# A change to a kernel

A Trainium2 kernel in Tile for eight cores. Each change is traced through the code before it is run; then its result is given, and at the end why.

## The inputs

From the reference program:

~~~python
kernel_name = 'mk_adj_preln_d4_adj_r2_2ba728'
~~~

The reference program's inputs, by name, type and shape, before any split over the cores:

~~~text
x: bfloat16 [4096, 128]
adj: bfloat16 [4096, 4096]
L0_gnn_W_in: bfloat16 [128, 128]
L0_gnn_W_out: bfloat16 [128, 128]
L1_gnn_W: bfloat16 [128, 128]
L1_gnn_b: bfloat16 [128]
L2_gnn_W: bfloat16 [128, 128]
L2_gnn_b: bfloat16 [128]
L3_gnn_W: bfloat16 [128, 128]
L3_gnn_b: bfloat16 [128]
~~~

## The kernel

This version passes the check below.

~~~python
from concourse import mybir
from concourse.masks import make_identity
BF = mybir.dt.bfloat16
F32 = mybir.dt.float32
ACT = mybir.ActivationFunctionType
ALU = mybir.AluOpType
EPS = 1e-5
NC_ = 8
T = 4
def input_shard_spec():
    rows = ("core_a", "core_b", "hbm")
    return {"adj": (rows, None), "x": (rows, None)}
def kernel(tc, ins, outs):
    nc = tc.nc
    out = outs[0]
    groups = [list(range(NC_))]
    with (
        tc.sbuf_pool(name="sb", bufs=1) as sb,
        tc.sbuf_pool(name="wk", bufs=4) as wk,
        tc.psum_pool(name="ps", bufs=2) as ps,
        tc.psum_pool(name="pz", bufs=1) as pz,
        tc.manual_schedule(
            engines={
                mybir.EngineType.PE, mybir.EngineType.SP, mybir.EngineType.Pool,
                mybir.EngineType.DVE, mybir.EngineType.Activation,
            }
        ),
    ):
        tab = sb.tile([128, 1], F32, name="tab")
        nc.vector.memset(tab[:], 0.0)
        nc.scalar.activation(tab[:], tab[:], ACT.Silu)
        x_bf = sb.tile([128, T, 128], BF, name="x_bf")
        nc.sync.dma_start(
            out=x_bf[:].rearrange("p (h s) f -> p h s f", h=2),
            in_=ins["x"][:, :].rearrange("(h p s) f -> p h s f", h=2, s=2),
        )
        w0 = sb.tile([128, 256], BF, name="w0")
        nc.scalar.dma_start(out=w0[:, 0:128], in_=ins["L0_gnn_W_in"][:, :])
        nc.scalar.dma_start(out=w0[:, 128:256], in_=ins["L0_gnn_W_out"][:, :])
        a = []
        for h in range(2):
            for cg in range(2):
                tiles = []
                for t in range(T):
                    t_ = sb.tile([128, 4, 256], BF, name=f"a{h}{cg}_{t}")
                    nc.sync.dma_start(
                        out=t_[:],
                        in_=ins["adj"][:, :].rearrange(
                            "(i p s) (c h j) -> i s h p c j", i=2, s=2, c=NC_, h=2
                        )[t // 2, t % 2, h, :, 4 * cg : 4 * cg + 4, :],
                    )
                    tiles.append(t_)
                a.append(tiles)
        w = []
        for l in (1, 2, 3):
            t_ = sb.tile([128, 128], BF, name=f"w{l}")
            nc.sync.dma_start(out=t_[:], in_=ins[f"L{l}_gnn_W"][:, :])
            w.append(t_)
        brow = sb.tile([128, 128], BF, name="brow")
        nc.gpsimd.memset(brow[:], 0.0)
        nc.sync.dma_start(out=brow[0:1, :], in_=ins["L1_gnn_b"][:].unsqueeze(0))
        bb = sb.tile([128, 3, 128], BF, name="bb")
        for k, l in enumerate((1, 2, 3)):
            nc.sync.dma_start(out=bb[:, k, :], in_=ins[f"L{l}_gnn_b"][:].unsqueeze(0).broadcast_to([128, 128]))
        warm = sb.tile([128, 512], BF, name="warm")
        nc.vector.memset(warm[:], 0.0)
        wps = pz.tile([128, 512], F32, name="wps", tag="z3")
        for k in range(8):
            nc.tensor.matmul(wps[:], warm[:, 0:128], warm[:], start=True, stop=True)
        idf = sb.tile([128, 128], F32, name="idf")
        make_identity(nc, idf[:])
        idb = sb.tile([128, 128], BF, name="idb")
        nc.vector.tensor_copy(idb[:], idf[:])
        e0 = sb.tile([128, 128], BF, name="e0")
        nc.vector.memset(e0[:], 0.0)
        nc.vector.memset(e0[0:1, :], 1.0)
        epsc = sb.tile([128, 1], F32, name="epsc")
        nc.vector.memset(epsc[:], EPS)
        mhalf = sb.tile([128, T], F32, name="mhalf")
        nc.vector.memset(mhalf[:], -0.5)
        xh = [sb.tile([128, 2, 128], F32, name=f"x{h}") for h in range(2)]
        xt = [xh[t // 2][:, t % 2, :] for t in range(T)]
        degp1_all = sb.tile([128, T], F32, name="degp1")
        degp1 = [degp1_all[:, t : t + 1] for t in range(T)]
        at_g = [sb.tile([128, 4, 512, 2], BF, name=f"at{g}") for g in range(4)]
        def at(c, jq, iq):
            return at_g[2 * (jq // 2) + c // 4][:, c % 4, iq * 128 : (iq + 1) * 128, jq % 2]
        def rstd(var, n, name, dp1=None):
            ve = wk.tile([128, n], F32, name=name + "v")
            if dp1 is None:
                nc.vector.tensor_scalar(ve[:], var, EPS, None, ALU.add)
            else:
                nc.vector.scalar_tensor_tensor(ve[:], var, EPS, dp1, ALU.add, ALU.mult)
            rs = wk.tile([128, n], F32, name=name)
            nc.gpsimd.tensor_tensor(rs[:], ve[:], mhalf[:, 0:n], ALU.pow)
            return rs
        def layernorm(src, dst, dp1=None):
            st = wk.tile([128, 6], F32, name="st")
            nc.vector.bn_stats(st[:], src)
            mv = wk.tile([128, 2], F32, name="mv")
            nc.vector.bn_aggr(mv[:], st[:])
            rs = rstd(mv[:, 1:2], 1, "rs", dp1)
            tmp = wk.tile([128, 128], F32, name="lt")
            nc.vector.tensor_scalar(tmp[:], src, mv[:, 0:1], 0.0, ALU.subtract, ALU.max)
            nc.gpsimd.tensor_scalar(dst[:], tmp[:], rs[:], 1.0, ALU.mult, ALU.mult)
        def transposes(g, t):
            a32 = a[g][t][:].rearrange("p c j -> p (c j)").bitcast(F32).rearrange("p (c q) -> p c q", c=4)
            tr = ps.tile([128, 4, 128], F32, name="tr", tag="tr")
            for c in range(4):
                nc.tensor.transpose(tr[:, c, :], a32[:, c, :], idf[:])
            at32 = at_g[g][:].rearrange("p c i v -> p (c i v)").bitcast(F32).rearrange("p (c i) -> p c i", c=4)
            nc.vector.tensor_copy(at32[:, :, t * 128 : (t + 1) * 128], tr[:])
        gi = sb.tile([128, T, 130], BF, name="gi")
        go = [sb.tile([128, 2, 130], BF, name=f"go{k}") for k in range(2)]
        for t_ in [gi] + go:
            nc.vector.memset(t_[:, :, 128:130], 1.0)
        st0 = sb.tile([128, T, 6], F32, name="st0")
        mv0 = sb.tile([128, T, 2], F32, name="mv0")
        for k in range(T):
            nc.vector.bn_stats(st0[:, k, :], x_bf[:, k, :])
        for k in range(T):
            nc.vector.bn_aggr(mv0[:, k, :], st0[:, k, :])
        rs0 = rstd(mv0[:, :, 1], T, "rs0")
        h0 = sb.tile([128, T, 128], BF, name="h0")
        for k in range(T):
            nc.vector.tensor_scalar(h0[:, k, :], x_bf[:, k, :], mv0[:, k, 0:1], 0.0, ALU.subtract, ALU.max)
        h0t_ps = pz.tile([128, T, 128], BF, name="h0t_ps", tag="z0")
        for t in range(T):
            nc.tensor.transpose(h0t_ps[:, t, :], h0[:, t, :], idb[:])
        h0t = [sb.tile([128, 2, 128], BF, name=f"h0t{k}") for k in range(2)]
        nc.scalar.copy(h0t[0][:], h0t_ps[:, 0:2, :])
        nc.vector.tensor_copy(h0t[1][:], h0t_ps[:, 2:4, :])
        go_ps = pz.tile([128, T, 128], F32, name="go_ps", tag="z1")
        gi_ps = pz.tile([128, T, 128], F32, name="gi_ps", tag="z2")
        def times_w0(g_ps, lo):
            for t in range(T):
                nc.tensor.matmul(
                    g_ps[:, t, :], h0t[t // 2][:, t % 2, :], w0[:, lo : lo + 128], start=True, stop=True
                )
        times_w0(go_ps, 128)
        for t in range(2):
            nc.scalar.activation(go[0][:, t, 0:128], go_ps[:, t, :], ACT.Copy, scale=rs0[:, t : t + 1])
        nc.vector.tensor_tensor(
            go[1][:, :, 0:128], go_ps[:, 2:4, :], rs0[:, 2:4].unsqueeze(2).broadcast_to([128, 2, 128]), ALU.mult
        )
        transposes(0, 0)
        times_w0(gi_ps, 0)
        for t in range(T):
            nc.scalar.activation(gi[:, t, 0:128], gi_ps[:, t, :], ACT.Copy, scale=rs0[:, t : t + 1])
        for t in range(T):
            nc.gpsimd.tensor_copy(xt[t], x_bf[:, t, :])
        gall = sb.tile([128, NC_, T, 130], BF, name="gall")
        pmsg = [sb.tile([128, NC_, 2, 130], BF, name=f"pmsg{h}") for h in range(2)]
        pall = [sb.tile([128, NC_, 2, 130], BF, name=f"pall{h}") for h in range(2)]
        hall = [[sb.tile([128, NC_, 128], BF, name=f"h{l}_{t}") for t in range(T)] for l in range(4)]
        hown = [[sb.tile([128, 128], BF, name=f"o{l}_{t}") for t in range(T)] for l in range(4)]
        fin = [sb.tile([128, NC_, 2, 128], BF, name=f"fin{h}") for h in range(2)]
        fown = [[sb.tile([128, 128], BF, name=f"fo{t}") for t in range(T)]][0]
        for h in range(2):
            nc.gpsimd.memset(pmsg[h][:, :, :, 129:130], 0.0)
        shared = [gall[:], pall[0][:], pall[1][:], fin[0][:], fin[1][:]] + [t_[:] for l in hall for t_ in l]
        with tc.collective(replica_groups=groups, shared_outs=shared, sems=23) as cc:
            sems = list(cc.sems)
            def gather(dst, src):
                s = sems.pop()
                inc = cc.remote_dma_broadcast_einops(dst, src, remote_sem=s, repeat="R p f -> S p R f")
                cc.wait_inc(s, inc, acquire=[dst])
            def exchange(dst, src):
                s = sems.pop()
                d, r = (t_[:].rearrange("p c a b -> p c (a b)") for t_ in (dst, src))
                inc = cc.remote_dma_broadcast_einops(d, r, remote_sem=s, rearrange="R P S F -> S P R F")
                cc.wait_inc(s, inc, acquire=[dst[:]])
            gather(gall[:].rearrange("p c t f -> p c (t f)"), gi[:].rearrange("p t f -> p (t f)"))
            acc = [pz.tile([128, 129], F32, name=f"acc{t}", tag=f"z{t}") for t in range(T)]
            def partials(g, k):
                h, c = g // 2, 4 * (g % 2) + k
                a4 = [t_[:, k].rearrange("p (q s) -> p q s", s=2) for t_ in a[g]]
                pp = ps.tile([128, 2, 129], F32, name="pp", tag="pp")
                for s in range(2):
                    for t in range(T):
                        nc.tensor.matmul(
                            pp[:, s, :], a4[t][:, :, s], go[t // 2][:, t % 2, 0:129], start=(t == 0), stop=(t == T - 1)
                        )
                nc.scalar.copy(pmsg[h][:, c, :, 0:129], pp[:])
                if c == NC_ - 1:
                    exchange(pall[h], pmsg[h])
            def a_gi(t, halfway=None):
                n = 0
                for jh in range(2):
                    for c in range(NC_):
                        for v in range(2):
                            jq = 2 * jh + v
                            nc.tensor.matmul(
                                acc[t][:], at(c, jq, t), gall[:, c, jq, 0:129], start=(n == 0), stop=(n == 31)
                            )
                            n += 1
                    if jh == 0 and halfway is not None:
                        halfway()
            def inv_deg(col, n, name):
                dg = wk.tile([128, n], F32, name=name + "g")
                nc.vector.tensor_copy(dg[:], col)
                dm = wk.tile([128, n], F32, name=name + "m")
                nc.vector.scalar_tensor_tensor(dm[:], dg[:], 0.0, dg[:], ALU.is_le, ALU.max)
                r = wk.tile([128, n], F32, name=name + "r")
                nc.vector.reciprocal(r[:], dm[:])
                return r, dg
            def col_part_0():
                for t in range(2):
                    sm = wk.tile([128, 130], F32, name="sm")
                    nc.vector.tensor_reduce(
                        sm[:], pall[0][:, :, t, :].rearrange("p r f -> p f r"), mybir.AxisListType.X, ALU.add
                    )
                    rc, _ = inv_deg(sm[:, 128:129], 1, "ce")
                    nc.vector.scalar_tensor_tensor(xt[t], sm[:, 0:128], rc[:], xt[t], ALU.mult, ALU.add)
            def col_part(h):
                sps = ps.tile([128, 2, 130], F32, name="sps", tag="tr")
                for r in range(NC_):
                    nc.tensor.matmul(
                        sps[:].rearrange("p t f -> p (t f)"), idb[:], pall[h][:, r, :, :].rearrange("p t f -> p (t f)"),
                        start=(r == 0), stop=(r == NC_ - 1),
                    )
                rc, _ = inv_deg(sps[:, :, 128], 2, "cd")
                for k in range(2):
                    t = 2 * h + k
                    nc.vector.scalar_tensor_tensor(
                        xt[t], sps[:, k, 0:128], rc[:, k : k + 1], xt[t], ALU.mult, ALU.add
                    )
            def row_part(t):
                rr, dg = inv_deg(acc[t][:, 128:129], 1, "rd")
                nc.vector.scalar_tensor_tensor(xt[t], acc[t][:, 0:128], rr[:], xt[t], ALU.mult, ALU.add)
                layernorm(xt[t], hown[0][t])
                gather(hall[0][t][:], hown[0][t][:])
                nc.vector.tensor_scalar(degp1[t], dg[:], 1.0, None, ALU.add)
            order = [(g, k) for g in range(4) for k in range(4)]
            for n in range(16):
                if n < 15:
                    transposes(*order[n + 1])
                partials(*order[n])
                if n == 13:
                    col_part_0()
            a_gi(0)
            row_part(0)
            a_gi(1)
            row_part(1)
            a_gi(2, lambda: col_part(1))
            row_part(2)
            a_gi(3)
            row_part(3)
            pending = []
            def tick():
                for p in list(pending):
                    p[0] -= 1
                    if p[0] <= 0:
                        pending.remove(p)
                        p[1]()
            def flush():
                while pending:
                    pending.sort(key=lambda p: p[0])
                    pending.pop(0)[1]()
            def start_steps(steps):
                for after, emit in steps:
                    if after == 0:
                        emit()
                    else:
                        pending.append([after, emit])
            def layer(l, blocks, own, finish):
                z, left = {}, {iq: T for iq in range(T)}
                for jq, iqs in blocks:
                    for iq in iqs:
                        if iq not in z:
                            z[iq] = pz.tile([128, 128], F32, name=f"z{iq}", tag=f"z{iq}")
                        left[iq] -= 1
                    for c in range(NC_):
                        for iq in iqs:
                            nc.tensor.matmul(
                                z[iq][:], hall[l][jq][:, c, :], at(c, jq, iq),
                                start=(left[iq] == T - 1 and c == 0),
                                stop=(left[iq] == 0 and c == NC_ - 1 and not own),
                            )
                            tick()
                    for iq in iqs:
                        if left[iq] == 0:
                            if own:
                                nc.tensor.matmul(z[iq][:], hown[l][iq][:], idb[:], start=False, stop=True)
                            start_steps(finish(iq, z[iq]))
            def norm_and_gather(l, iq):
                layernorm(xt[iq], hown[l][iq], degp1[iq])
                gather(hall[l][iq][:], hown[l][iq][:])
            def z_copy(z):
                zt = wk.tile([128, 128], BF, name="zt")
                nc.scalar.copy(zt[:], z[:])
                return zt
            def times_w(zt, k, iq, bias=False):
                zw = ps.tile([128, 128], F32, name="zw", tag=("tr", "pp")[iq % 2])
                if bias:
                    nc.tensor.matmul(zw[:], e0[:], brow[:], start=True, stop=False)
                nc.tensor.matmul(zw[:], zt[:], w[k][:], start=not bias, stop=True)
                return zw
            def tiles(iq, *names):
                return [wk.tile([128, 128], F32, name=n) for n in names]
            def norm_steps(t0, iq, l):
                st = wk.tile([128, 6], F32, name="st")
                mv = wk.tile([128, 2], F32, name="mv")
                ve = wk.tile([128, 1], F32, name="ve")
                rs = wk.tile([128, 1], F32, name="rs")
                tmp = wk.tile([128, 128], F32, name="lt")
                dst = hown[l][iq]
                def var_rstd():
                    nc.vector.scalar_tensor_tensor(ve[:], mv[:, 1:2], EPS, degp1[iq], ALU.add, ALU.mult)
                    nc.gpsimd.tensor_tensor(rs[:], ve[:], mhalf[:, 0:1], ALU.pow)
                def last():
                    nc.gpsimd.tensor_scalar(dst[:], tmp[:], rs[:], 1.0, ALU.mult, ALU.mult)
                    gather(hall[l][iq][:], dst[:])
                return [
                    (t0, lambda: nc.vector.bn_stats(st[:], xt[iq])),
                    (t0 + 5, lambda: nc.vector.bn_aggr(mv[:], st[:])),
                    (t0 + 8, var_rstd),
                    (t0 + 9, lambda: nc.vector.tensor_scalar(
                        tmp[:], xt[iq], mv[:, 0:1], 0.0, ALU.subtract, ALU.max)),
                    (t0 + 13, last),
                ]
            def norm_sqrt_steps(t0, iq, l):
                st = wk.tile([128, 6], F32, name="st")
                mv = wk.tile([128, 2], F32, name="mv")
                sd = wk.tile([128, 1], F32, name="sd")
                rs = wk.tile([128, 1], F32, name="rs")
                tmp = wk.tile([128, 128], F32, name="lt")
                dst = hown[l][iq]
                def root():
                    nc.scalar.activation(sd[:], mv[:, 1:2], ACT.Sqrt, bias=epsc[:], scale=1.0)
                    nc.vector.tensor_scalar(tmp[:], xt[iq], mv[:, 0:1], 0.0, ALU.subtract, ALU.max)
                def last():
                    nc.vector.tensor_scalar(dst[:], tmp[:], rs[:], dis[:, iq : iq + 1], ALU.mult, ALU.mult)
                    gather(hall[l][iq][:], dst[:])
                return [
                    (t0, lambda: nc.vector.bn_stats(st[:], xt[iq])),
                    (t0 + 5, lambda: nc.vector.bn_aggr(mv[:], st[:])),
                    (t0 + 8, root),
                    (t0 + 13, lambda: nc.vector.reciprocal(rs[:], sd[:])),
                    (t0 + 16, last),
                ]
            def w_steps(z, k, iq, bias=False):
                zt = wk.tile([128, 128], BF, name="zt")
                zw = ps.tile([128, 128], F32, name="zw", tag=("tr", "pp")[iq % 2])
                def mm():
                    if bias:
                        nc.tensor.matmul(zw[:], e0[:], brow[:], start=True, stop=False)
                    nc.tensor.matmul(zw[:], zt[:], w[k][:], start=not bias, stop=True)
                return zw, [(0, lambda: nc.scalar.copy(zt[:], z[:])), (8, mm)]
            def gcn_steps(zw, k, iq, dst):
                (y,) = tiles(iq, "y")
                return [
                    (9, lambda: nc.vector.scalar_tensor_tensor(
                        y[:], zw[:], dis[:, iq : iq + 1], bb[:, k, :], ALU.mult, ALU.add)),
                    (15, lambda: nc.vector.scalar_tensor_tensor(dst, y[:], 0.0, xt[iq], ALU.max, ALU.add)),
                ]
            def fin_1a(iq, z):
                zw, steps = w_steps(z, 0, iq)
                (zb,) = tiles(iq, "zb")
                def act():
                    nc.scalar.activation(hown[1][iq][:], zb[:], ACT.Silu)
                    gather(hall[1][iq][:], hown[1][iq][:])
                return steps + [
                    (9, lambda: nc.vector.tensor_tensor(zb[:], zw[:], bb[:, 0, :], ALU.add)),
                    (13, act),
                ]
            def fin_1b(iq, z):
                zw, steps = w_steps(z, 0, iq, bias=True)
                (sl,) = tiles(iq, "sl")
                def act():
                    nc.scalar.activation(sl[:], zw[:], ACT.Silu)
                    if iq == T - 1:
                        nc.scalar.activation(tab[:], epsc[:], ACT.Sqrt)
                return steps + [
                    (10, act),
                    (14, lambda: nc.vector.tensor_tensor(xt[iq], xt[iq], sl[:], ALU.add)),
                ] + norm_steps(19, iq, 2)
            def fin_2(iq, z):
                zw, steps = w_steps(z, 1, iq)
                return steps + gcn_steps(zw, 1, iq, xt[iq]) + norm_sqrt_steps(20, iq, 3)
            out_v = out[:, :].rearrange("(c h q s) f -> h q c s f", c=NC_, h=2, s=2)
            def fin_3(iq, z):
                zw, steps = w_steps(z, 2, iq)
                def send():
                    gather(fin[iq // 2][:, :, iq % 2, :], fown[iq][:])
                    if iq % 2 == 1:
                        nc.sync.dma_start(out=out_v[iq // 2], in_=fin[iq // 2][:])
                return steps + gcn_steps(zw, 2, iq, fown[iq][:]) + [(16, send)]
            ALL = (0, 1, 2, 3)
            layer(
                0,
                [(0, (0, 1)), (1, (0, 1)), (0, (2,)), (1, (2,)), (2, (0, 1)), (0, (3,)), (3, (0,)), (3, (1,)),
                 (2, (2,)), (3, (2,)), (1, (3,)), (2, (3,)), (3, (3,))],
                False, fin_1a,
            )
            dis = sb.tile([128, T], F32, name="dis")
            nc.gpsimd.tensor_tensor(dis[:], degp1_all[:], mhalf[:], ALU.pow)
            layer(
                1,
                [(0, (0, 1)), (1, (0, 1)), (2, (0, 1)), (3, (0,)), (3, (1,))]
                + [(jq, (iq,)) for iq in (2, 3) for jq in ALL],
                False, fin_1b,
            )
            layer(
                2,
                [(0, (0, 1)), (1, (0, 1)), (0, (2, 3)), (2, (0, 1)), (3, (0,)), (3, (1,)), (1, (2,)), (2, (2,)), (3, (2,)),
                 (1, (3,)), (2, (3,)), (3, (3,))],
                True, fin_2,
            )
            layer(
                3,
                [(0, (0, 1)), (1, (0, 1)), (0, (2,)), (1, (2,)), (2, (0, 1)), (2, (2,)), (3, (0,)), (3, (1,)),
                 (3, (2,))] + [(jq, (3,)) for jq in ALL],
                True, fin_3,
            )
            flush()
~~~

## The check

Each version is built for the chip and then run in the instruction-level simulator with its race detector on. The run must end, and the outputs must be finite and agree with the reference within bounds. A version can fail by a data race, a semaphore race, a deadlock, NaN or inf, wrong values, a read of memory that it has not written, or a refusal by the build. The simulator fills memory that was never written with NaN and refuses most reads of bytes that still belong to an earlier tile. Tile gives a tile its slot at its first write; tiles of one tag take their slots in the order in which the code first writes them, while other ready work may be reordered; a deadlock over slots is found when the kernel is built.

## Change 1, to the kernel above

~~~diff
--- before.py
+++ after.py
@@ -28,6 +28,7 @@
     ):
         tab = sb.tile([128, 1], F32, name="tab")
         nc.vector.memset(tab[:], 0.0)
+        tab2 = sb.tile([128, 1], BF, name="tab2")
         nc.scalar.activation(tab[:], tab[:], ACT.Silu)
         x_bf = sb.tile([128, T, 128], BF, name="x_bf")
         nc.sync.dma_start(
@@ -51,17 +52,6 @@
                     )
                     tiles.append(t_)
                 a.append(tiles)
-        w = []
-        for l in (1, 2, 3):
-            t_ = sb.tile([128, 128], BF, name=f"w{l}")
-            nc.sync.dma_start(out=t_[:], in_=ins[f"L{l}_gnn_W"][:, :])
-            w.append(t_)
-        brow = sb.tile([128, 128], BF, name="brow")
-        nc.gpsimd.memset(brow[:], 0.0)
-        nc.sync.dma_start(out=brow[0:1, :], in_=ins["L1_gnn_b"][:].unsqueeze(0))
-        bb = sb.tile([128, 3, 128], BF, name="bb")
-        for k, l in enumerate((1, 2, 3)):
-            nc.sync.dma_start(out=bb[:, k, :], in_=ins[f"L{l}_gnn_b"][:].unsqueeze(0).broadcast_to([128, 128]))
         warm = sb.tile([128, 512], BF, name="warm")
         nc.vector.memset(warm[:], 0.0)
         wps = pz.tile([128, 512], F32, name="wps", tag="z3")
@@ -85,6 +75,29 @@
         at_g = [sb.tile([128, 4, 512, 2], BF, name=f"at{g}") for g in range(4)]
         def at(c, jq, iq):
             return at_g[2 * (jq // 2) + c // 4][:, c % 4, iq * 128 : (iq + 1) * 128, jq % 2]
+        blk = [sb.tile([128, 4, 4, 2, 32], F32, name=f"blk{u}") for u in range(4)]
+        stg = [sb.tile([128, 4, 4, 2, 32], F32, name=f"stg{u}") for u in range(4)]
+        def pairs(g, t):
+            return a[g][t][:].rearrange("p c j -> p (c j)").bitcast(F32)
+        def block_transposes(g, t):
+            nc.vector.transpose(
+                blk[2 * g + t // 2][:, :, :, t % 2, :],
+                pairs(g, t).rearrange("p (c a s) -> p a c s", c=4, a=4),
+            )
+        def block_moves(u):
+            for b in range(4):
+                nc.sync.dma_start(
+                    out=stg[u][:, b].rearrange("p c t r -> p (c t r)"),
+                    in_=blk[u][32 * b : 32 * b + 32].rearrange("p a c t r -> p a (c t r)").transpose([1, 0, 2]),
+                )
+        def block_order(u, copy):
+            g = u // 2
+            for k in range(2):
+                t = 2 * (u % 2) + k
+                copy(
+                    at_g[g][:, :, t * 128 : (t + 1) * 128, :].rearrange("p c (b r) v -> p b c (r v)", b=4),
+                    stg[u][:, :, :, k, :].rearrange("p b c r -> p b c r").bitcast(BF),
+                )
         def rstd(var, n, name, dp1=None):
             ve = wk.tile([128, n], F32, name=name + "v")
             if dp1 is None:
@@ -104,7 +117,7 @@
             nc.vector.tensor_scalar(tmp[:], src, mv[:, 0:1], 0.0, ALU.subtract, ALU.max)
             nc.gpsimd.tensor_scalar(dst[:], tmp[:], rs[:], 1.0, ALU.mult, ALU.mult)
         def transposes(g, t):
-            a32 = a[g][t][:].rearrange("p c j -> p (c j)").bitcast(F32).rearrange("p (c q) -> p c q", c=4)
+            a32 = pairs(g, t).rearrange("p (c q) -> p c q", c=4)
             tr = ps.tile([128, 4, 128], F32, name="tr", tag="tr")
             for c in range(4):
                 nc.tensor.transpose(tr[:, c, :], a32[:, c, :], idf[:])
@@ -143,8 +156,9 @@
         nc.vector.tensor_tensor(
             go[1][:, :, 0:128], go_ps[:, 2:4, :], rs0[:, 2:4].unsqueeze(2).broadcast_to([128, 2, 128]), ALU.mult
         )
-        transposes(0, 0)
         times_w0(gi_ps, 0)
+        for t in range(T):
+            block_transposes(0, t)
         for t in range(T):
             nc.scalar.activation(gi[:, t, 0:128], gi_ps[:, t, :], ACT.Copy, scale=rs0[:, t : t + 1])
         for t in range(T):
@@ -170,6 +184,7 @@
                 d, r = (t_[:].rearrange("p c a b -> p c (a b)") for t_ in (dst, src))
                 inc = cc.remote_dma_broadcast_einops(d, r, remote_sem=s, rearrange="R P S F -> S P R F")
                 cc.wait_inc(s, inc, acquire=[dst[:]])
+            nc.gpsimd.tensor_copy(tab2[:], a[2][0][:, 0, 0:1])
             gather(gall[:].rearrange("p c t f -> p c (t f)"), gi[:].rearrange("p t f -> p (t f)"))
             acc = [pz.tile([128, 129], F32, name=f"acc{t}", tag=f"z{t}") for t in range(T)]
             def partials(g, k):
@@ -184,18 +199,14 @@
                 nc.scalar.copy(pmsg[h][:, c, :, 0:129], pp[:])
                 if c == NC_ - 1:
                     exchange(pall[h], pmsg[h])
-            def a_gi(t, halfway=None):
-                n = 0
-                for jh in range(2):
-                    for c in range(NC_):
-                        for v in range(2):
-                            jq = 2 * jh + v
-                            nc.tensor.matmul(
-                                acc[t][:], at(c, jq, t), gall[:, c, jq, 0:129], start=(n == 0), stop=(n == 31)
-                            )
-                            n += 1
-                    if jh == 0 and halfway is not None:
-                        halfway()
+            def a_gi(t, jh, first, last):
+                for c in range(NC_):
+                    for v in range(2):
+                        jq = 2 * jh + v
+                        nc.tensor.matmul(
+                            acc[t][:], at(c, jq, t), gall[:, c, jq, 0:129],
+                            start=(first and c == 0 and v == 0), stop=(last and c == NC_ - 1 and v == 1),
+                        )
             def inv_deg(col, n, name):
                 dg = wk.tile([128, n], F32, name=name + "g")
                 nc.vector.tensor_copy(dg[:], col)
@@ -204,14 +215,6 @@
                 r = wk.tile([128, n], F32, name=name + "r")
                 nc.vector.reciprocal(r[:], dm[:])
                 return r, dg
-            def col_part_0():
-                for t in range(2):
-                    sm = wk.tile([128, 130], F32, name="sm")
-                    nc.vector.tensor_reduce(
-                        sm[:], pall[0][:, :, t, :].rearrange("p r f -> p f r"), mybir.AxisListType.X, ALU.add
-                    )
-                    rc, _ = inv_deg(sm[:, 128:129], 1, "ce")
-                    nc.vector.scalar_tensor_tensor(xt[t], sm[:, 0:128], rc[:], xt[t], ALU.mult, ALU.add)
             def col_part(h):
                 sps = ps.tile([128, 2, 130], F32, name="sps", tag="tr")
                 for r in range(NC_):
@@ -231,20 +234,46 @@
                 layernorm(xt[t], hown[0][t])
                 gather(hall[0][t][:], hown[0][t][:])
                 nc.vector.tensor_scalar(degp1[t], dg[:], 1.0, None, ALU.add)
-            order = [(g, k) for g in range(4) for k in range(4)]
-            for n in range(16):
-                if n < 15:
-                    transposes(*order[n + 1])
-                partials(*order[n])
-                if n == 13:
-                    col_part_0()
-            a_gi(0)
+            for k in range(4):
+                partials(0, k)
+                block_transposes(1, k)
+            for u in range(4):
+                block_moves(u)
+            w = []
+            for l in (1, 2, 3):
+                t_ = sb.tile([128, 128], BF, name=f"w{l}")
+                nc.sync.dma_start(out=t_[:], in_=ins[f"L{l}_gnn_W"][:, :])
+                w.append(t_)
+            brow = sb.tile([128, 128], BF, name="brow")
+            nc.gpsimd.memset(brow[:], 0.0)
+            nc.sync.dma_start(out=brow[0:1, :], in_=ins["L1_gnn_b"][:].unsqueeze(0))
+            bb = sb.tile([128, 3, 128], BF, name="bb")
+            for k, l in enumerate((1, 2, 3)):
+                nc.sync.dma_start(out=bb[:, k, :], in_=ins[f"L{l}_gnn_b"][:].unsqueeze(0).broadcast_to([128, 128]))
+            for k in range(4):
+                partials(1, k)
+                transposes(2, k)
+            for k in range(4):
+                partials(2, k)
+                transposes(3, k)
+            for k in range(4):
+                partials(3, k)
+            block_order(0, nc.vector.tensor_copy)
+            block_order(1, nc.vector.tensor_copy)
+            block_order(2, nc.vector.tensor_copy)
+            block_order(3, nc.scalar.copy)
+            for t in range(3):
+                a_gi(t, 1, True, False)
+            a_gi(0, 0, False, True)
+            col_part(0)
             row_part(0)
-            a_gi(1)
+            a_gi(3, 1, True, False)
+            a_gi(1, 0, False, True)
             row_part(1)
-            a_gi(2, lambda: col_part(1))
+            col_part(1)
+            a_gi(2, 0, False, True)
             row_part(2)
-            a_gi(3)
+            a_gi(3, 0, False, True)
             row_part(3)
             pending = []
             def tick():
~~~

### Trace

1. The diff in order, without judgement.
   - `tab2`, a BF [128,1] tile, is added.
   - The loads of `w`, `brow` and `bb`, with the Pool memset of `brow`, move later.
   - `blk` and `stg` are added: four F32 tiles each, [128,4,4,2,32]. Four helpers come with them: `pairs`, `block_transposes` (DVE), `block_moves` (SP DMA) and `block_order` (DVE or ACT).
   - `transposes` now reads through `pairs`.
   - `transposes(0, 0)` is removed, and four block transposes of group 0 follow `times_w0(gi_ps, 0)`.
   - A Pool copy into `tab2` precedes the first gather.
   - `a_gi` is split by `jh`, with explicit `first` and `last`.
   - `col_part_0` (a DVE reduction) is replaced by `col_part(0)`, with PSUM tag `tr`.
   - The loop over `order` becomes separate loops, and the `a_gi`, `col_part` and `row_part` calls are reordered.

2. Space. The four big sets are `a`, `at_g`, `blk` with `stg`, and `hall`. Each takes 32 KiB per partition, 128 KiB in all. `gall`, `pmsg`, `pall`, `fin`, `hown` and `fown` add about 37 KiB, and the small tiles with four `wk` buffers about 20 KiB. The sum is near 186 KiB, under the roughly 208 KiB usable. PSUM stays at two tags times two buffers plus `z0` to `z3`, which is eight banks.

3. Block transpose. `pairs(g,t)` is [128, 512] F32: 4*256 BF is 1024 BF, or 512 words. "p (c a s) -> p a c s" gives [128,4,4,32], and the output `blk[2*g+t//2][:, :, :, t%2, :]` has the same shape. The Trainium skill says that the DVE transposes 32x32 blocks independently. With source partition 32b+r and word q=32a+s, the result is `blk[32b+s, a, c, t%2, r]`. For g=0, t=0 it goes to `blk[0]` slot 0. For g=0, t=3 it goes to `blk[1]` slot 1, and for g=1, t=3 to `blk[3]` slot 1. All eight halves are filled, from `a[0]` and `a[1]`, whose loads are issued earlier. Both operands are in SBUF, start at partition 0 and have three free dims.

4. Block move. The target is `stg[32a+s, b, c, t, r] = blk[32b+s, a, c, t, r]`. The output `stg[u][:, b]` is [128,256]. The input `blk[u][32*b:32*b+32]` becomes [32,4,256] and, after `.transpose([1, 0, 2])`, [4,32,256]. Read in order, flat row 32a+s of the source is (a, s), and it pairs with output partition 32a+s. For b=0, row 0 is blk partition 0, a=0. Row 33 is partition 1, a=1, and lands on stg partition 33. For b=3, row 127 is partition 127, a=3, and lands on partition 127. The element counts agree: 4*32*256 = 128*256.

5. Is that source legal? Its dim 0 is the element step of `a`, and its dim 1 steps partitions. The Trainium skill's DMA page warns that an SBUF-side pattern whose later dim steps partitions builds and runs on a chip but mis-addresses, since the DGE takes partitions from dim 0. It adds that the compiler rejects the plain transposed form. The two sides also differ in rank. This stays open: the printed code does not show how the builder lowers this pattern or how the simulator walks it. Under an access-pattern walk the mapping of step 4 is exact. Under a DGE-style walk, steps of 1024 words would leave the 1024-word row and read other tiles.

6. Block order. The destination `at_g[g][:, :, t*128:(t+1)*128, :]` as "p c (b r) v -> p b c (r v)" is [128,4,4,64]; r has step 2 and v step 1, so they merge. The source `stg[u][:, :, :, k, :]` is [128,4,4,32] F32, and its bitcast to BF is [128,4,4,64]. Column i = t*128+32b+r, c and v match `at32[q, c, t*128+p]` in `transposes`. u=0 covers t=0,1 of g=0, and u=3 covers t=2,3 of g=1. `at_g[0]` and `at_g[1]` are therefore wholly written, and `transposes(2,k)` and `transposes(3,k)` fill the other two. No reader precedes them: `a_gi(t, 1, ...)` touches jq 2 and 3, hence `at_g[2]` and `at_g[3]` only, and `a_gi(0, 0, ...)` comes after all four `block_order` calls.

7. Accumulation. `a_gi(0,1,True,False)` starts only at c=0, v=0 and never stops. `a_gi(0,0,False,True)` never starts and stops at c=7, v=1. Each of `acc[0]` to `acc[2]` thus sees 32 matmuls with one start. Could three open groups clear each other's bits? The Trainium skill's PSUM page limits the clear to one bank and its quadrants, and tags `z0` to `z3` are separate banks. `acc[3]` starts after `row_part(0)` in `z3`, whose earlier tile was only the warm-up.

8. Column sums. `col_part(0)` sums `pall[0]` over r with the identity. Column 129 of `pmsg` is zeroed by memset and 0:129 by the ACT copy, so all 130 columns are defined. `xt[0]` and `xt[1]` get it before `row_part(0)` and `row_part(1)`. `col_part(1)` comes before `row_part(2)`. The tag `tr` holds eight transposes, then two `sps` tiles, each read by DVE before reuse. No slot cycle appears.

9. Could the queues block each other?
   - Pool waits at the `tab2` copy for `a[2][0]`, whose load is already issued on SP and depends on nothing later.
   - SP waits in `block_moves(2)` for `block_transposes(1, 0..1)`, which need only `a[1]`.
   - DVE reaches the `block_order` calls after the copies of `transposes(3,k)`, which need only PE and `a[3]`.
   - PE needs `gall` for `a_gi`; Pool sends it once `tab2` and `gi` are done.
   - ACT runs `block_order(3)` after the last partial copy.

   There is no back edge.

10. Moved loads and semaphores. `w`, `brow` and `bb` are assigned before `layer(0, ...)` and first read inside it. The `brow` memset still precedes its DMA, and Tile orders the overlap. The pops remain 1 + 2 + 16 + 4 = 23, equal to `sems=23`, in the same order on every core. The removed `col_part_0` took its read of `pall[0]` along, and `col_part(0)` reads the same acquired tile.

11. Forecast. Indexing, groups, slots and waits close. The riskiest new access is the `.transpose([1, 0, 2])` source in `block_moves`, left open in step 5. If it failed, it would be by refusal or by a read outside the tile. As an access pattern it is bounded and pairs row 32a+s with partition 32a+s, as `block_order` expects. A pass is the likelier outcome, with that DMA as the main doubt.

Verdict before the run: it passes the check (chance of passing: 62 in 100).

### Result

The version was refused by the build.

~~~text
ValueError: I-347: neuron-cc cannot compile the DMA traced at kernel.py:108. Its source access pattern on blk0_181 is [[256, 4], [1024, 32], [1, 256]] ([step, count] in elements, after Bass reshaped it to match the other side), starting at element 0. Dim 0 has a step of 256, but dim 0 on SB visits partitions, which are 1024 elements apart in this tensor. To stay inside one partition, make that partition dim 0 with a count of 1 and put the steps in later dims, for example tile[p : p + 1, :].rearrange("o (a b) -> o a b", b=...). To visit several partitions, step a multiple of 1024 elements, or issue one DMA for each step of dim 0.
~~~

## Trying a fix

Step 5 raised this fault: in the source on blk0_181, `.transpose([1, 0, 2])` makes the a step, [256, 4], dim 0, while partitions are 1024 elements apart and come second. Each a needs its own DMA, with the 32 source partitions first.

~~~diff
--- before.py
+++ after.py
@@ -87,8 +87,9 @@
         def block_moves(u):
             for b in range(4):
-                nc.sync.dma_start(
-                    out=stg[u][:, b].rearrange("p c t r -> p (c t r)"),
-                    in_=blk[u][32 * b : 32 * b + 32].rearrange("p a c t r -> p a (c t r)").transpose([1, 0, 2]),
-                )
+                for q in range(4):
+                    nc.sync.dma_start(
+                        out=stg[u][32 * q : 32 * q + 32, b].rearrange("p c t r -> p (c t r)"),
+                        in_=blk[u][32 * b : 32 * b + 32, q].rearrange("p c t r -> p (c t r)"),
+                    )
         def block_order(u, copy):
             g = u // 2
~~~

Both sides become [32, 256] with partitions in dim 0 and one contiguous run per partition, and block (b, q) still lands on partitions 32q to 32q+31 at index b. Sixty-four DMAs replace sixteen, with no new tile and no collective semaphore. The refusal may have hidden a fault in the bitcast copies of `block_order` or in the strided DVE transpose; the indexing of both closes, so a pass is likelier. Chance of passing: 80 in 100.

The patched version passed the check.

The pass confirms that the kernel builds and meets the check with one DMA for each `b` and `q`; the patched version was not run on a chip. The patch cures the fault. It gives up the single transfer per `b`: 64 DMAs stand in place of 16, and the block transposes, moves and copies of the change all stay. No other printed DMA has a transposed SBUF source.

## Why change 1 failed

On SBUF, a step in dim 0 moves between partitions, so it has to be a multiple of the tile's partition row, or its count has to be 1. The rule is the message's; the Trainium skill's page on DMA gives the same basis, that partitions come from dim 0 only.

Before the change no DMA moved data between partitions of SBUF: `transposes` did that on the TensorEngine, through PSUM.

On a chip. The build refuses this version, so no program exists and nothing reaches a chip.

The trace in hindsight. Step 5 reached the faulty operand and cited the right page, but left its legality open: "the printed code does not show how the builder lowers this pattern". Two of its own facts already pointed to a refusal. Dim 0 was "the element step of `a`", 256 against a row of 1024, and the page it used says that the plain transposed form is rejected.

Step 11 took a bounded access pattern as the likelier reading and forecast a pass. Multiplying out the `blk` shape and writing the [step, count] pairs would have shown a dim 0 that steps part of a row.

Step 4's mapping is right as index arithmetic, and the patched version keeps it, but it does not bear on legality. The recounts in steps 2, 7 and 10 (128 KiB, 32 matmuls, 23 semaphores) hold. Step 10 is inexact on one point that changes nothing: `brow` is first read through `fin_1b` in `layer(1, ...)`, not inside `layer(0, ...)`.

To carry over. When a new DMA transposes or rearranges an SBUF operand, write out its [step, count] pairs and check that dim 0 steps whole partition rows of that tile or has a count of 1, and that no later dim steps partitions. A correct element mapping does not make the pattern legal.
